# A change to a kernel

A Trainium2 kernel in raw Bass. Each change is traced through the code before it is run; then its result is given, and at the end why.

## The inputs

From the reference program:

~~~python
kernel_name = 'mk_perceiver_d2_seqx_r2_bd2e25'
~~~

The reference program's inputs, by name, type and shape:

~~~text
x: float32 [8, 64, 512]
ctx_768: float32 [8, 1601, 384]
mask_BxS_bf1: bool [8, 64]
mask_BxS2_bf1: bool [8, 1601]
L0_xattn_Wq: float32 [512, 512]
L0_xattn_Wk: float32 [384, 512]
L0_xattn_Wv: float32 [384, 512]
L0_xattn_Wout: float32 [512, 512]
L0_xattn_bout: float32 [512]
L0_attn_Wq: float32 [512, 512]
L0_attn_Wk: float32 [512, 512]
L0_attn_Wv: float32 [512, 512]
L0_ffn_router_weight: float32 [8, 512]
L0_ffn_router_bias: float32 [8]
L0_ffn_gate_up_proj: float32 [8, 512, 1024]
L0_ffn_gate_up_bias: float32 [8, 1024]
L0_ffn_down_proj: float32 [8, 512, 512]
L0_ffn_down_bias: float32 [8, 512]
L1_xattn_Wq: float32 [512, 128]
L1_xattn_Wk: float32 [384, 128]
L1_xattn_Wv: float32 [384, 512]
L1_xattn_W_film_in: float32 [512, 1024]
L1_xattn_b_film_in: float32 [1024]
L1_xattn_W_film_out: float32 [512, 1024]
L1_xattn_b_film_out: float32 [1024]
L1_xattn_g_norm_in: float32 [512]
L1_xattn_b_norm_in: float32 [512]
L1_xattn_g_norm_out: float32 [512]
L1_xattn_b_norm_out: float32 [512]
L1_xattn_g_ffn: float32 [512]
L1_xattn_b_ffn: float32 [512]
L1_xattn_W1: float32 [512, 2048]
L1_xattn_b1: float32 [2048]
L1_xattn_W2: float32 [2048, 512]
L1_xattn_b2: float32 [512]
L1_xattn_log_dt: float32 [512]
L1_xattn_A_re: float32 [512, 64]
L1_xattn_A_im: float32 [512, 64]
L1_xattn_C_re: float32 [512, 64]
L1_xattn_C_im: float32 [512, 64]
L1_xattn_D_skip: float32 [512]
L1_xattn_mod_gate: float32 []
L1_attn_Q: float32 [64, 512, 16]
L1_attn_K: float32 [64, 512, 16]
L1_attn_V: float32 [64, 512, 16]
L1_attn_W: float32 [512, 64, 16]
L1_ffn_W1: float32 [8, 512, 2048]
L1_ffn_b1: float32 [8, 2048]
L1_ffn_W2: float32 [8, 2048, 512]
L1_ffn_b2: float32 [8, 512]
L1_ffn_gate_W: float32 [512, 8]
L1_ffn_shared_W: float32 [512, 512]
L1_ffn_shared_b: float32 [512]
L1_ffn_gamma: float32 [512]
L1_ffn_beta: float32 [512]
~~~

## The kernel

This version passes the check below. Parts that the changes do not touch are left out, as marked.

~~~python
import math
from contextlib import ExitStack
from itertools import accumulate
import numpy as np
import concourse.bass as bass
from concourse import mybir
F32 = mybir.dt.float32
F32R = mybir.dt.float32r
U8 = mybir.dt.uint8
ALU = mybir.AluOpType
ACT = mybir.ActivationFunctionType
AXIS = mybir.AxisListType
P = 128
B, S, D = 8, 64, 512
TOK = B * S
TT = TOK // P
KC = D // P
CTX, CD = 1601, 384
CC = CD // P
# ... lines 20 to 25 left out
IDLE = 14
# ... lines 27 to 30 left out
class Core:
    def __init__(self, nc, ctx):
        self.nc, self.ctx = nc, ctx
        self.left_over = []
    def sb(self, ctx, name, shape, dt=F32, side="left"):
        return ctx.enter_context(self.nc.sbuf_tensor(name, list(shape), dt, side=side))
    def pb(self, ctx, name, shape, dt=F32):
        return ctx.enter_context(self.nc.psum_tensor(name, list(shape), dt))
    def sems(self, ctx, stage, names):
        made = [self.nc.alloc_semaphore(name=f"{stage}_{n}") for n in names.split()]
        ctx.callback(self.left_over.extend, made)
        return made
# ... lines 43 to 48 left out
        for semaphore in semaphores:
# ... lines 50 to 52 left out
class Norm:
    def __init__(self, core, ctx, name, src, normed, gamma=None, beta=None, side="left"):
        self.core, self.src, self.normed, self.gamma, self.beta = core, src, normed, gamma, beta
# ... lines 56 to 60 left out
        self.stats_ready, self.mv_ready, self.rstd_ready, self.normed_ready = core.sems(
            ctx, name, "stats_ready mv_ready rstd_ready normed_ready")
# ... lines 63 to 72 left out
    def inverse_deviation(self, pool):
        G = self.core.nc.gpsimd
# ... lines 75 to 95 left out
class BlockNorm(Norm):
    def feed(self, dve, t):
        V = self.core.nc.vector
        V.bn_stats(self.stats[:, t, :], self.src[:, t, :]).then_inc(self.stats_ready, 1)
        dve.wait_ge(self.stats_ready, t + 1)
        V.bn_aggr(self.mv[:, t, :], self.stats[:, t, :]).then_inc(self.mv_ready, 1)
    def begin(self, pool):
        self.core.nc.gpsimd.memset(self.half[:, :], -0.5).then_inc(self.rstd_ready, 1)
    def deviation(self, pool, t):
        G, one = self.core.nc.gpsimd, slice(t, t + 1)
        pool.wait_ge(self.mv_ready, t + 1)
        G.tensor_scalar_add(self.var[:, one], self.mv[:, t, 1:2], EPS).then_inc(self.rstd_ready, 1)
        pool.wait_ge(self.rstd_ready, 2 * t + 2)
        G.tensor_tensor(self.rstd[:, one], self.var[:, one], self.half[:, one], ALU.pow).then_inc(self.rstd_ready, 1)
# ... lines 110 to 120 left out
    def scaled(self, dve, t):
        dve.wait_ge(self.mv_ready, t + 1)
        dve.wait_ge(self.rstd_ready, 2 * t + 3)
        self.core.nc.vector.tensor_scalar(self.normed[:, t, :], self.src[:, t, :], self.mv[:, t, 0:1], self.rstd[:, t:t + 1],
                                          ALU.subtract, ALU.mult).then_inc(self.normed_ready, 1)
def norm_stage(core, name, src, normed, normed_t, ident, gamma=None, beta=None, out=None, ahead=None):
    nc = core.nc
    with ExitStack() as ctx:
        norm = Norm(core, ctx, name, src, normed, gamma, beta)
        tps = core.pb(ctx, f"{name}_tps", [P, TT, KC, P]) if normed_t is not None else None
        t_ready, = core.sems(ctx, name, "t_ready")
        with nc.Block() as block:
            if ahead is not None:
                @block.sync
                def _(sp):
                    ahead(sp)
            @block.vector
            def _(dve):
                norm.statistics(dve)
                norm.rows(dve)
                if out is not None:
                    for t in range(TT):
                        dve.wait_ge(norm.normed_ready, norm.rows_ready(t))
                        nc.vector.tensor_tensor(out[:, t, :], out[:, t, :], normed[:, t, :], ALU.add)
            @block.gpsimd
            def _(pool):
                norm.inverse_deviation(pool)
            if normed_t is not None:
                @block.tensor
                def _(pe):
                    for n in range(IDLE):
                        nc.tensor.transpose(tps[:, TT - 1, n % KC, :], ident[:, :], ident[:, :])
                    for t in range(TT):
                        pe.wait_ge(norm.normed_ready, norm.rows_ready(t))
                        for c in range(KC):
                            last = nc.tensor.transpose(tps[:, t, c, :], normed[:, t, c * P:(c + 1) * P], ident[:, :])
                        last.then_inc(t_ready, 1)
                @block.scalar
                def _(act):
# ... lines 160 to 166 stand in the diff
        qp = core.sb(ctx, "x0_qp", [P, CC, H, TOK])
        PIECE = CC * 512
        GR = -(-KT // 4)
        assert GR == -(-CTX // 512) == 4 and 4 * CD == PIECE
        groups = [(4 * g, min(KT, 4 * g + 4)) for g in range(GR)]
        columns = [(512 * n, min(512 * n + 512, CTX)) for n in range(GR)]
        chunks = [(400 * n, 400 * n + 400 if n < GR - 1 else CTX) for n in range(GR)]
        PIECES = 2 * GR
        filters = FilterTiles(core, ctx, k, (xn, xt), w)
        stage = core.sb(ctx, "x0_stage", [P, 2, PIECE])
        in0, in1, in2, in3, wv_in, x_in = core.sems(ctx, "x0", "in0 in1 in2 in3 wv_in x_in")
# ... lines 178 to 184 stand in the diff
                return slots[n][:, 0:CC * (b - a)].rearrange("p (c n) -> p c n", c=CC)
            a, b = groups[n - GR]
            return slots[n - GR][0:P if b < KT else LAST, 0:(b - a) * CD].rearrange("p (t n) -> p t n", n=CD)
        def load(sp, b, n):
            slot = staged(n)
            if n < GR:
                lo, hi = columns[n]
                sp.dma_start(slot, w["ctxT"][bass.ds(b, 1), :, lo:hi].rearrange("b (c p) n -> p (b c) n", p=P)
                             ).then_inc(piece_in[n], 16)
            else:
# ... lines 195 to 200 left out
                sp.dma_start(slot, source).then_inc(piece_in[n - GR], 16)
        both = ctx.enter_context(ExitStack())
        EVEN = CTX + CTX % 2
        WIDE = CD + 2
        N_UNITS = B * H // 2
        R = H // 2
# ... lines 207 to 212 stand in the diff
                "inv_ready t_ready pth_ready pt_ready o_ready o_scaled ot_ready ot_stored")
        def turned(u, g):
            return s_ps[:, g, :] if u == N_UNITS - 1 else t_ps[:, g % 2, :]
        def piece(n):
            if n < GR:
                a, b = columns[n]
                return staged(n), cxt[:, 0, :, a:b], cxt[:, 1, :, a:b]
            a, b = groups[n - GR]
            rows = P if b < KT else LAST
            return staged(n), cx[0:rows, 0, a:b, 0:CD], cx[0:rows, 1, a:b, 0:CD]
        def low_key(dve, b, n):
            slot, high, low = piece(n)
            dve.wait_ge(high_ready, b * PIECES + n + 1)
            nc.vector.tensor_tensor(low, slot, high.bitcast(F32), ALU.subtract).then_inc(lowt_ready, 1)
        def high_part(act, b, n):
            slot, high, _ = piece(n)
            act.wait_ge(piece_in[n % GR], b * 32 + (16 if n < GR else 32))
            nc.scalar.copy(high, slot).then_inc(high_ready, 1)
        def queries(pool, u):
            b, r = u // R, u % R
            if u >= 2:
                pool.wait_ge(s_ready, (u - 1) * GR)
            source = qp[:, :, 2 * r:2 * r + 2, b * S:(b + 1) * S]
            high, low = (qs[:, u % 2, part, :, :].rearrange("p c (h s) -> p c h s", h=2) for part in range(2))
            if u >= 1:
                pool.wait_ge(qs_ready, u)
# ... lines 239 to 275 stand in the diff
                        if n >= 4:
                            pe.wait_ge((even_used, odd_used)[half], n // 2 - 1)
                        nc.tensor.matmul(ps[:, 4 + n % 4, :], wkt[lo:lo + DH, pair, c * P:(c + 1) * P],
                                         qt[lo:lo + DH, pair, :], start=True, stop=True
# ... lines 280 to 324 stand in the diff
                    for b in range(B):
                        for n in range(GR):
# ... lines 327 to 329 left out
                        for n in range(0 if b else 2, GR):
                            sp.wait_ge(lowt_ready, b * GR + n + 1)
# ... lines 332 to 334 left out
                    sp.dma_start(x[:, :, :], w["x"].rearrange("(t p) n -> p t n", p=P)).then_inc(x_in, 16)
                @block.gpsimd
                def _(pool):
                    nc.gpsimd.tensor_scalar(cx[:, 0, :, CD:CD + 1], ident[:, 0:KT].rearrange("p (t n) -> p t n", n=1), 0.0, 1.0,
                                            ALU.mult, ALU.add).then_inc(pad_ready, 1)
                    nc.gpsimd.tensor_scalar(cx[:, 1, :, CD:CD + 1], ident[:, 0:KT].rearrange("p (t n) -> p t n", n=1), 0.0, None,
                                            ALU.mult).then_inc(pad_ready, 1)
                    nc.gpsimd.tensor_scalar(cx[:, :, :, CD + 1:WIDE], ident[:, 0:2 * KT].rearrange("p (a t n) -> p a t n", a=2, n=1), 0.0, None,
                                            ALU.mult).then_inc(pad_ready, 1)
                    filters.table(pool)
                    def low_values(b):
                        for g in range(GR):
# ... lines 347 to 353 stand in the diff
                            queries(pool, u + 2)
                        if u % R == R - 1 and u // R + 1 < B:
                            pool.wait_ge(o_ready, (u + 1) * GR)
# ... lines 357 to 377 stand in the diff
                            pe.wait_ge(exp_ready, u + 1)
                        if u * GR + g >= 2 and u < N_UNITS - 1:
                            pe.wait_ge(pt_ready, u * GR + g - 1)
                        for t in range(a, b):
                            rows = P if t < KT - 1 else LAST
                            last = nc.tensor.transpose(turned(u, g)[0:rows, (t - a) * P:(t - a + 1) * P],
                                                       pr[:, t * P:t * P + rows], ident[:, :])
                        last.then_inc(t_ready, 1)
# ... lines 386 to 391 stand in the diff
                                    turn(u + 1, n)
                            if u % R == 0:
# ... lines 394 to 401 left out
                    def turn_out(u):
# ... lines 403 to 405 left out
                        for c in range(CC):
# ... lines 407 to 418 stand in the diff
                            turn_out(u - 1)
                    turn_out(N_UNITS - 1)
                @block.vector
                def _(dve):
# ... lines 423 to 440 stand in the diff
                        dve.wait_ge(pth_ready, u * GR + g + 1)
# ... lines 442 to 448 stand in the diff
                        final = u == N_UNITS - 1
                        if not final:
                            low_weights(u, 0)
                        if slot >= 5 and not final:
                            filters.product(dve, (0, 2, 3)[slot - 5], 0)
                        if not final:
                            low_weights(u, 1)
                        if slot >= 5 and not final:
# ... lines 457 to 463 stand in the diff
                        if slot == 0:
                            filters.multiples(dve, i)
                            filters.turns(dve)
                        if slot == 1:
# ... lines 468 to 489 left out
                        nc.vector.reciprocal(inv[:, u % 2:u % 2 + 1], o_ps[:, CD:CD + 1]).then_inc(inv_ready, 1)
# ... lines 491 to 493 left out
                        nc.vector.tensor_scalar(o[:, u % 2, :], o_ps[:, 0:CD], inv[:, u % 2:u % 2 + 1], None,
# ... lines 495 to 515 stand in the diff
                        after = u // R + 1 if u // R + 1 < B else None
                        for g, (a, b) in enumerate(groups):
                            rows = P if b < KT else LAST
                            act.wait_ge(t_ready, u * GR + g + 1)
                            if u >= 1:
                                act.wait_ge(o_ready, (u - 1) * GR + g + 1)
                            nc.scalar.copy(pt[0:rows, 0, a:b, :],
                                           turned(u, g)[0:rows, 0:(b - a) * P].rearrange("p (t n) -> p t n", n=P)
                                           ).then_inc(pth_ready, 1)
                            if after and u % R == R - 2 and g >= 1:
# ... lines 526 to 532 stand in the diff
                            filters.magnitudes(act, u // 8)
                        if u % 8 == 2:
# ... lines 535 to 546 left out
        with ExitStack() as c2:
# ... lines 548 to 552 left out
            wout_in, bout_in, a_ready, at_ready, y_ready, xb_ready, x_ready = core.sems(
# ... lines 554 to 558 left out
                def _(sp):
                    sp.dma_start(wout[:, :, :], w["L0_xattn_Wout"].rearrange("(c p) n -> p c n", p=P)).then_inc(wout_in, 16)
                    sp.dma_start(bout[:, :], bcast(w["L0_xattn_bout"])).then_inc(bout_in, 16)
                    after.load(sp)
                @block.gpsimd
                def _(pool):
                    norm.begin(pool)
                    for t in range(TT - 1):
                        norm.deviation(pool, t)
# ... lines 568 to 586 left out
                def _(act):
                    for m in range(KC):
                        act.wait_ge(a_ready, m + 1)
                        nc.scalar.copy(at[:, m, :], a_ps[:, m, :]).then_inc(at_ready, 1)
# ... lines 591 to 608 left out
class SelfWeights:
# ... lines 610 to 616 left out
    def load(self, sp):
        w = self.w
        for slot, name, s in ((0, "L0_attn_Wq", self.in_q), (1, "L0_attn_Wk", self.in_k)):
            sp.dma_start(self.wqk[:, slot, :, :], w[name].rearrange("(c p) n -> p c n", p=P)).then_inc(s, 16)
        for a, name in enumerate(("rope_cos", "rope_sin")):
            sp.dma_start(self.tables[:, a, :, :], w[name].rearrange("(c p) n -> p c n", p=P)).then_inc(self.in_tab, 16)
        sp.dma_start(self.wv[:, :, :], w["L0_attn_Wv"].rearrange("(c p) n -> p c n", p=P)).then_inc(self.in_v, 16)
        sp.dma_start(self.mask[:, :], w["mask_L0"]).then_inc(self.in_mask, 16)
def self_attention_L0(core, x, xn, ident, weights, norm, sent, back):
    nc = core.nc
    HALF = KC // 2
    PARTS = ((0, 0), (1, 0), (0, 1))
# ... lines 629 to 631 left out
    with ExitStack() as ctx:
# ... lines 633 to 638 left out
        pr = core.sb(ctx, "s0_pr", [P, TT, P])
# ... lines 640 to 642 left out
        ps = core.pb(ctx, "s0_ps", [P, 8, 512])
        tps = ps[:, 4:8, :].rearrange("p t (c n) -> p t c n", c=KC)
        zero_ready, zeroed, t_ready, xh_ready, xl_ready, wh_ready, wl_ready, vh_ready, vl_ready = core.sems(
            ctx, "s0w", "zero_ready zeroed t_ready xh_ready xl_ready wh_ready wl_ready vh_ready vl_ready")
        qk_ready, prod_ready, rot_ready, v_ready, v_copied, s_ready, sm_ready, max_ready, exp_ready, inv_ready, p_ready, pt_ready, y_ready = \
# ... lines 648 to 657 left out
            def _(sp):
                sp.wait_ge(zero_ready, 1)
                for scratch in (sent, back):
                    sp.dma_start(scratch.rearrange("(t p) n -> p t n", p=P), zero[:, :].unsqueeze(1).broadcast_to([P, scratch.shape[0] // P, D])
                                 ).then_inc(zeroed, 16)
                sp.wait_ge(zeroed, 32)
            @block.gpsimd
            def _(pool):
                norm.deviation(pool, TT - 1)
                nc.gpsimd.memset(zero[:, :], 0.0).then_inc(zero_ready, 1)
# ... lines 668 to 789 left out
class Mixture:
    def __init__(self, core, ctx, name, route_w, route_b, w):
        E = EXPERTS
# ... lines 793 to 795 left out
        self.before = core.sb(ctx, f"{name}_before", [P, P])
# ... lines 797 to 803 left out
    def load(self, sp):
        sp.dma_start(self.wr[:, :, :], self.route_w.rearrange("(c p) n -> p c n", p=P)).then_inc(self.w_in, 16)
        if self.route_b is not None:
            sp.dma_start(self.br[:, :], bcast(self.route_b)).then_inc(self.w_in, 16)
        sp.dma_start(self.before[:, :], self.w["before"]).then_inc(self.before_in, 16)
        sp.dma_start(self.numbers[:, :], self.w["numbers"]).then_inc(self.before_in, 16)
class ExpertWeights:
    def __init__(self, core, ctx, name, up_w, up_b, down_w, down_b, up_rows=None):
# ... lines 812 to 818 left out
        c_in0, c_in1, w1_in0, w1_in1, w2_in0, w2_in1, b1_in0, b1_in1, rows_in0, rows_in1 = core.sems(
            ctx, f"{name}w", "c_in0 c_in1 w1_in0 w1_in1 w2_in0 w2_in1 b1_in0 b1_in1 rows_in0 rows_in1")
        self.c_in = (c_in0, c_in1)
        self.w1_in, self.w2_in, self.b1_in, self.rows_in = (w1_in0, w1_in1), (w2_in0, w2_in1), (b1_in0, b1_in1), (rows_in0, rows_in1)
# ... lines 823 to 825 left out
    def bias(self, e):
# ... lines 827 to 840 left out
class Shared:
# ... lines 842 to 844 left out
        self.rows = core.sb(ctx, "m1_rows", [P, 3, D])
        self.w_in, = core.sems(ctx, "m1s", "w_in")
    def load(self, sp):
        sp.dma_start(self.ws[:, :, :], self.w["L1_ffn_shared_W"].rearrange("(c p) n -> p c n", p=P)).then_inc(self.w_in, 16)
        for n, k in enumerate(("L1_ffn_shared_b", "L1_ffn_gamma", "L1_ffn_beta")):
            sp.dma_start(self.rows[:, n, :], bcast(self.w[k])).then_inc(self.w_in, 16)
def experts(core, name, x, xn, xt, acc, chosen, weights, shared, hidden, gated, normalise, sent, back, out, begun=None):
    nc = core.nc
    E = EXPERTS
# ... lines 854 to 858 left out
    w1_in, w2_in, b1_in, rows_in = weights.w1_in, weights.w2_in, weights.b1_in, weights.rows_in
# ... lines 860 to 870 left out
    with ExitStack() as ctx:
        sc = core.sb(ctx, f"{name}_sc", [P, TT, 2 * E])
        pb = core.sb(ctx, f"{name}_pb", [P, TT, E])
# ... lines 874 to 900 left out
        norm = begun or Norm(core, ctx, f"{name}_n", x, xn)
        last_norm = Norm(core, ctx, f"{name}_l", acc, acc) if shared else None
        ps = core.pb(ctx, f"{name}_ps", [P, 8, 512])
        tps = ps[:, 0:TT, :].rearrange("p t (c n) -> p t c n", c=KC)
        l_ps, n_ps, c_ps, g_ps, o_ps = ps[:, 0, 0:TT * E], ps[:, 1, 0:TT * E], ps[0:E, 2, 0:P], ps[0:1, 3, 0:E], ps[:, 2, 256:256 + E]
        first_ps = ps[:, 0, :].rearrange("p (c n) -> p c n", c=KC)
        a_ps = ps[:, 0:TT, :]
        s_ps = ps[:, 4:8, :]
# ... lines 909 to 912 left out
        t_ready, xt_ready, l_ready, steps, exp_ready, gate_ready, picked_ready, taken_ready, c_ready, \
            count_ready, padded_ready, n_ready, o_ready, ones_ready, hot_ready, row_ready, rows_sent, most_ready = core.sems(
                ctx, f"{name}r", "t_ready xt_ready l_ready steps exp_ready gate_ready picked_ready taken_ready "
                "c_ready count_ready padded_ready n_ready o_ready ones_ready hot_ready row_ready rows_sent most_ready")
        x_in, x_ready, xg_ready, up_ready, h_ready, down_ready, y_ready, y_out, all_out, w1_free, w2_free, half_taken, bias_added, \
            parts, sig_ready, back_in0, back_in1, back_in2, back_in3, sum_ready = core.sems(
# ... lines 919 to 926 stand in the diff
        back_in = (back_in0, back_in1, back_in2, back_in3)
        yg = w1[:, 0, :, :].rearrange("p c n -> p (c n)")[:, 0:KEPT * TT * D].rearrange("p (k t n) -> p k t n", k=KEPT, t=TT)
# ... lines 929 to 1494 left out
        weights = ExpertWeights(core, ctx, "e0", w["L0_ffn_gate_up_proj"], w["L0_ffn_gate_up_bias"],
                                w["L0_ffn_down_proj"], w["L0_ffn_down_bias"])
# ... lines 1497 to 1501 left out
        shared = Shared(core, ctx, w)
        weights = ExpertWeights(core, ctx, "e1", w["L1_ffn_W1"], w["L1_ffn_b1"], w["L1_ffn_W2"], w["L1_ffn_b2"],
                                w["L1_ffn_b1_rows"])
        experts(core, "e1", x, xn, xt, acc, chosen, weights, shared, 2048, False, True, sent, back, out, norm)
class AttentionWeights:
    R = 4
# ... lines 1508 to 1511 left out
        self.norm = BlockNorm(core, ctx, "n8", x, xn)
# ... lines 1513 to 1518 left out
    def load(self, sp):
        for slot, name, s in ((0, "L1_attn_Q", self.in_q), (1, "L1_attn_K", self.in_k)):
            sp.dma_start(self.wqk[:, slot, :, :], self.w[name].rearrange("(c p) n -> p c n", p=P)).then_inc(s, 16)
def self_attention_L1(core, x, ident, w, weights, norm):
# ... lines 1523 to 1525 left out
    G = 4
    NG = H // G
    U = TT * NG
    AHEAD = 3
    R = weights.R
    PARTS = ((0, 0), (1, 0), (0, 1))
# ... lines 1532 to 1543 left out
        pr = core.sb(ctx, "s1_pr", [P, AHEAD, G, P])
# ... lines 1545 to 1551 left out
        ps = core.pb(ctx, "s1_ps", [P, 8, 512])
# ... lines 1553 to 1565 left out
            def _(sp):
                sp.dma_start(wv[:, :, :], w["L1_attn_V"].rearrange("(c p) n -> p c n", p=P)).then_inc(in_v, 16)
                for j in range(2):
                    sp.dma_start(mask[:, j * P:(j + 1) * P], w["mask_L1"]).then_inc(in_m, 16)
                sp.wait_ge(vl_ready, 2)
                sp.dma_start(wz[:, :, :], w["L1_attn_W"].rearrange("(c p) n -> p c n", p=P)).then_inc(in_z, 16)
# ... lines 1572 to 1673 left out
                def exponent(u):
                    act.wait_ge(max_ready, u + 1)
                    for k in range(G):
                        one = pr[:, u % AHEAD, k, :]
                        last = nc.scalar.activation(one, one, ACT.Exp, bias=red[:, u % AHEAD, 0, k:k + 1],
                                                    accum_out=red[:, u % AHEAD, 1, k:k + 1])
                    last.then_inc(exp_ready, 1)
# ... lines 1681 to 1707 left out
            def _(pool):
                norm.begin(pool)
                for t in range(TT - 1):
                    norm.deviation(pool, t)
# ... lines 1712 to 1797 left out
    R = S // STEP
# ... lines 1799 to 1804 left out
        self.core, self.k, self.w = core, k, w
        N, R, STEP = self.N, self.R, self.STEP
        self.par = core.sb(ctx, "k_par", [P, 4, KC, N])
        self.dts = core.sb(ctx, "k_dts", [P, KC])
        self.mult = core.sb(ctx, "k_mult", [P, 2 * R])
        self.dta = core.sb(ctx, "k_dta", [P, 2, N])
        self.mag = core.sb(ctx, "k_mag", [P, 2 * R, N])
        self.pw, self.both = (s[:, :, :].rearrange("p t n -> p (t n)").rearrange("p (a m n) -> p a m n", a=2, n=N)
                              for s in scratch)
# ... lines 1814 to 1818 left out
    def load(self, sp):
        sp.dma_start(self.dts[:, :], self.w["L1_xattn_log_dt"]).then_inc(self.k_in, 16)
        for n, name in enumerate(("A_re", "A_im", "C_re", "C_im")):
            sp.dma_start(self.par[:, n, :, :], self.w[f"L1_xattn_{name}"].rearrange("(c p) n -> p c n", p=P)).then_inc(self.k_in, 16)
# ... lines 1823 to 1844 left out
        mult = self.mult[:, :].unsqueeze(2).broadcast_to(shape)
# ... lines 1846 to 1908 left out
        V, R, STEP = self.core.nc.vector, self.R, self.STEP
# ... lines 1910 to 1937 left out
        self.turned = core.sb(right, "x1_cxt", [P, PAIR, CC, CTX], side="right")
        self.queries = core.sb(left, "x1_qp", [P, CC, 4, TOK])
# ... lines 1940 to 1944 left out
        wv, bf, rows, dft, inverse, tm, mg = (flat[:, a:b] for a, b in zip(starts, starts[1:]))
        self.wv = wv.rearrange("p (c n) -> p c n", c=CC)
        self.bf = bf.rearrange("p (a n) -> p a n", a=2)
        self.rows = rows.rearrange("p (a n) -> p a n", a=3)
# ... lines 1949 to 1980 left out
        after = AttentionWeights(core, hold, w, x, xn)
        feed_forward(core, x, xn, xt, y, ident, forward, after, norm)
    return after
def top_attention(core, normalise, k, xn, xt, c_t, ct, spec_k, mix, ident, w):
    nc = core.nc
    H, DH, TOP = 4, 32, 32
    HALVES = H // 2
    TAKEN = -3e38
    with ExitStack() as ctx:
        qp, cxt = mix.queries, mix.turned
        wq = core.sb(ctx, "x1_wq", [P, KC, H * DH])
        wkt = core.sb(ctx, "x1_wkt", [P, CD])
# ... lines 1993 to 1996 left out
        qs = core.sb(ctx, "x1_qs", [P, HALVES, CC, P])
# ... lines 1998 to 2009 left out
        norm = Norm(core, ctx, "n4", xn, xt, gamma=mix.rows[:, 0, :], beta=mix.rows[:, 1, :])
# ... lines 2011 to 2038 left out
        s_ps = core.pb(ctx, "x1_s_ps", [P, 4 * 512])
# ... lines 2040 to 2097 left out
                def queries():
                    pe.wait_ge(early_even, HALVES)
                    pe.wait_ge(early_odd, HALVES)
                    for n in range(H * CC):
                        h, c = 2 * (n // (2 * CC)) + n % 2, n % (2 * CC) // 2
                        if n >= 4:
                            pe.wait_ge(query_used, n - 3)
                        nc.tensor.matmul(query_place(n), wkt[h * DH:(h + 1) * DH, c * P:(c + 1) * P], qt[h * DH:(h + 1) * DH, :],
                                         start=True, stop=True).then_inc(query_ready, 1)
# ... lines 2107 to 2227 left out
                def exponent(b, r):
                    unit, j = b * HALVES + r, b % PAIR
                    act.wait_ge(steps, unit * PASSES + 2)
                    nc.scalar.mul(red[:, r, 0:1], best[:, r, 0:1], -1.0).then_inc(neg_ready, 1)
                    act.wait_ge(neg_ready, unit + 1)
                    nc.scalar.activation(sc[:, j, r, :], sc[:, j, r, :], ACT.Exp, bias=red[:, r, 0:1])
# ... lines 2234 to 2296 left out
                def queries(b, r):
                    if b == 1:
                        pool.wait_ge(query_used, (r + 1) * 2 * CC)
                    pool.wait_ge(s_ready, (b - 1) * HALVES + r + 1)
                    nc.gpsimd.tensor_copy(qs[:, r, :, :].rearrange("p c (h s) -> p c h s", h=2),
                                          qp[:, :, 2 * r:2 * r + 2, b * S:(b + 1) * S]).then_inc(qs_ready, 1)
# ... lines 2303 to 2392 left out
    R = 6
    GROUPS = 4
    PARTS = ((0, 0), (1, 0), (0, 1))
# ... lines 2396 to 2400 left out
        ps = core.pb(ctx, "mx_ps", [P, 8, 512])
# ... lines 2402 to 2412 left out
            def _(sp):
                forward.load_up(sp)
# ... lines 2415 to 2505 left out
        self.core, self.src, self.normed, self.by_act = core, src, normed, by_act
# ... lines 2507 to 2572 left out
        ps = core.pb(ctx, "mx_ps2", [P, 8, 512])
        sp_ready, spec_ready, y_ready, scaled = core.sems(ctx, "mx", "sp_ready spec_ready y_ready scaled")
        with nc.Block() as block:
            @block.sync
            def _(sp):
                forward.load_down(sp)
# ... lines 2579 to 2619 left out
            def _(act):
                norm.act_total(act, 0)
                norm.act_total(act, 1)
                norm.act_squares(act, 0)
                norm.act_squares(act, 1)
            @block.gpsimd
            def _(pool):
                norm.pool_half(pool)
                for t in range(2):
                    norm.pool_minus(pool, t)
                for t in range(2):
                    norm.pool_rstd(pool, t)
# ... lines 2632 to 2637 left out
        bias = core.sb(ctx, "ff_b2", [P, D], side="right")
        spare = turned[:, :, :, :].rearrange("p a c n -> p (a c n)")[:, 2048 // P * D:2048 // P * D + 2 * D].rearrange("p (c n) -> p c n", n=D)
        self.rows = (bias[:, :], spare[:, 0, :], spare[:, 1, :])
# ... lines 2641 to 2653 left out
def feed_forward(core, x, xn, xt, y, ident, forward, after, norm):
    nc = core.nc
    FC, R = 2048 // P, after.R
    LATE = R
    PARTS = ((0, 0), (1, 0), (0, 1))
    w1, w2, b1, rows, columns = forward.w1, forward.w2, forward.b1, forward.rows, forward.columns
    with ExitStack() as ctx:
# ... lines 2661 to 2664 left out
        ps = core.pb(ctx, "ff_ps", [P, 8, 512])
# ... lines 2666 to 2671 left out
        tps = ps[:, 0:TT, :].rearrange("p t (c n) -> p t c n", c=KC)
# ... lines 2673 to 2678 left out
        with nc.Block() as block:
            @block.sync
            def _(sp):
                after.load(sp)
# ... lines 2683 to 2789 left out
            def _(dve):
# ... lines 2791 to 2842 left out
                def block_next(t):
# ... lines 2844 to 2846 left out
                    dve.wait_ge(x_done, t + 1)
                    following.feed(dve, t)
                def next_low(t):
                    dve.wait_ge(nh_ready, t + 1)
                    here = xs[:, :, :, t * P:(t + 1) * P]
                    V.tensor_tensor(here[:, 1, :, :], turned(t), here[:, 0, :, :].bitcast(F32), ALU.subtract).then_inc(nl_ready, 1)
# ... lines 2853 to 2859 left out
                dve.wait_ge(turn_ready, TT - 1)
# ... lines 2861 to 2863 left out
def build_program(nc, w, out):
    with ExitStack() as ctx:
        core = Core(nc, ctx)
        x = core.sb(ctx, "x", [P, TT, D])
        xn = core.sb(ctx, "xn", [P, TT, D])
# ... lines 2869 to 2887 stand in the diff
        with ExitStack() as hold:
            weights = cross_attention_L1(core, norm("n3"), hold, x, xn, xt, k, ident, w)
            norm_e1 = BlockNorm(core, ctx, "e1_n", x, xn, side="right")
            self_attention_L1(core, x, ident, w, weights, norm_e1)
# ... lines 2892 to 2961 left out
~~~

## The check

Each version is built for the chip and then run in the instruction-level simulator with its race detector on. The run must end, and the outputs must be finite and agree with the reference within bounds. A version can fail by a data race, a semaphore race, a deadlock, NaN or inf, wrong values, a read of memory that it has not written, or a refusal by the build. The simulator fills memory that was never written with NaN and refuses most reads of bytes that still belong to an earlier tile.

## Change 1, to the kernel above

~~~diff
--- before.py
+++ after.py
@@ -160,7 +160,7 @@
                     for t in range(TT):
                         act.wait_ge(t_ready, t + 1)
                         nc.scalar.copy(normed_t[:, :, t * P:(t + 1) * P], tps[:, t, :, :])
-def cross_attention_L0(core, normalise, hold, x, xn, xt, k, ident, w):
+def cross_attention_L0(core, hold, x, xn, xt, k, ident, w):
     nc = core.nc
     H, DH = 8, 64
     with ExitStack() as ctx:
@@ -178,7 +178,7 @@
         wv = stage[:, 0, :].rearrange("p (c n) -> p c n", c=CC)
         piece_in = (in0, in1, in2, in3)
         lent = x[:, :, :].rearrange("p t n -> p (t n)")
-        slots = (lent[:, 0:PIECE], stage[:, 0, :], stage[:, 1, :], lent[:, PIECE:TT * D])
+        slots = (stage[:, 0, :], stage[:, 1, :], lent[:, 0:PIECE], lent[:, PIECE:TT * D])
         def staged(n):
             if n < GR:
                 a, b = columns[n]
@@ -207,6 +207,11 @@
         PARTS = ((0, 0), (1, 0), (0, 1))
         cxt = core.sb(both, "x0_cxt", [P, 2, CC, EVEN], F32R)
         qs = core.sb(both, "x0_qs", [P, 2, 2, CC, P], F32R)
+        pr = core.sb(both, "x0_pr", [P, CTX])
+        nmost = core.sb(both, "x0_nmost", [P, 2])
+        nmax = core.sb(both, "x0_nmax", [P, 2])
+        ps = core.pb(both, "x0_ps", [P, 8, 512])
+        s_ps, t_ps, o_ps, ot_ps = ps[:, 0:GR, :], ps[:, GR:GR + 2, :], ps[:, 6, :], ps[:, 7, :]
         pad_ready, high_ready, lowt_ready, low_ready, qh_ready, qs_ready, s_ready, most_ready, max_ready, exp_ready, inv_ready, \
             t_ready, pth_ready, pt_ready, o_ready, o_scaled, ot_ready, ot_stored = core.sems(
                 both, "x0", "pad_ready high_ready lowt_ready low_ready qh_ready qs_ready s_ready most_ready max_ready exp_ready "
@@ -239,37 +244,88 @@
             nc.gpsimd.tensor_copy(high, source).then_inc(qh_ready, 1)
             pool.wait_ge(qh_ready, u + 1)
             nc.gpsimd.tensor_tensor(low, source, high.bitcast(F32), ALU.subtract).then_inc(qs_ready, 1)
+        def scores(pe, u, n):
+            a, b = chunks[n]
+            if n == 0:
+                pe.wait_ge(qs_ready, u + 1)
+                if u >= 1:
+                    pe.wait_ge(exp_ready, u)
+            if u % R == 0:
+                pe.wait_ge(lowt_ready, u // R * GR + n + 1)
+            b += b % 2
+            for m, (p, q) in enumerate(PARTS):
+                for c in range(CC):
+                    last = nc.tensor.matmul(s_ps[:, n, 0:b - a], qs[:, u % 2, p, c, :], cxt[:, q, c, a:b],
+                                            start=(m + c == 0), stop=(m + c == len(PARTS) + CC - 2))
+            last.then_inc(s_ready, 1)
+        def row_max(dve, u):
+            dve.wait_ge(s_ready, (u + 1) * GR)
+            if u >= 2:
+                dve.wait_ge(exp_ready, u - 1)
+            nc.vector.reduce_max(nmost[:, u % 2:u % 2 + 1], s_ps[:, :, 0:400], AXIS.XY, negate=True).then_inc(most_ready, 1)
+            dve.wait_ge(most_ready, u + 1)
+            nc.vector.scalar_tensor_tensor(nmax[:, u % 2:u % 2 + 1], s_ps[:, GR - 1, 400:401], -1.0, nmost[:, u % 2:u % 2 + 1],
+                                           ALU.mult, ALU.min).then_inc(max_ready, 1)
+        def exponent(act, u):
+            act.wait_ge(max_ready, u + 1)
+            if u >= 1:
+                act.wait_ge(t_ready, u * GR)
+            nc.scalar.activation(pr[:, 0:GR * 400].rearrange("p (g n) -> p g n", g=GR), s_ps[:, :, 0:400], ACT.Exp,
+                                 bias=nmax[:, u % 2:u % 2 + 1])
+            nc.scalar.activation(pr[:, GR * 400:CTX], s_ps[:, GR - 1, 400:401], ACT.Exp,
+                                 bias=nmax[:, u % 2:u % 2 + 1]).then_inc(exp_ready, 1)
         with ExitStack() as c2:
             wq = core.sb(c2, "x0_wq", [P, KC, D])
             wkt = core.sb(c2, "x0_wkt", [P, KC, CD])
             qt = core.sb(c2, "x0_qt", [P, KC, TOK])
-            wq_in, q_ready, qt_ready, even_ready, even_used, odd_ready, odd_used = core.sems(
-                c2, "x0", "wq_in q_ready qt_ready even_ready even_used odd_ready odd_used")
+            norm = BlockNorm(core, c2, "n0", x, xn)
+            ident_in, turn_ready, xt_ready, wq_in, wk_in, q_ready, qt_ready, even_ready, even_used, odd_ready, odd_used = core.sems(
+                c2, "x0", "ident_in turn_ready xt_ready wq_in wk_in q_ready qt_ready even_ready even_used odd_ready odd_used")
+            rows_in = core.sems(c2, "x0", "rows_in0 rows_in1 rows_in2 rows_in3")
+            tps = ps[:, 4:8, :].rearrange("p t (c n) -> p t c n", c=KC)
+            EARLY = 2 * 2 * CC
             with nc.Block() as block:
                 @block.sync
                 def _(sp):
+                    rows = w["x"].rearrange("(t p) n -> p t n", p=P)
+                    for t in range(TT):
+                        sp.dma_start(x[:, t, :], rows[:, t, :]).then_inc(rows_in[t], 16)
+                    sp.dma_start(ident[:, :], w["ident"]).then_inc(ident_in, 16)
                     sp.dma_start(wq[:, :, :], w["L0_xattn_Wq"].rearrange("(c p) n -> p c n", p=P)).then_inc(wq_in, 16)
-                    sp.dma_start(wkt[:, :, :], w["L0_xattn_WkT"].rearrange("(c p) n -> p c n", p=P)).then_inc(wq_in, 16)
-            normalise()
-            ps = core.pb(c2, "x0_ps", [P, 8, 512])
-            with nc.Block() as block:
-                @block.sync
-                def _(sp):
-                    for n in range(GR):
-                        load(sp, 0, n)
+                    load(sp, 0, 0)
+                    sp.dma_start(wkt[:, :, :], w["L0_xattn_WkT"].rearrange("(c p) n -> p c n", p=P)).then_inc(wk_in, 16)
+                    load(sp, 0, 1)
+                    sp.wait_ge(norm.normed_ready, TT)
+                    load(sp, 0, 2)
+                    load(sp, 0, 3)
                     filters.load(sp)
                     for n in range(2):
                         sp.wait_ge(lowt_ready, n + 1)
                         load(sp, 0, GR + n)
                 @block.tensor
                 def _(pe):
-                    pe.wait_ge(wq_in, 32)
+                    pe.wait_ge(ident_in, 16)
+                    for n in range(IDLE):
+                        nc.tensor.transpose(tps[:, TT - 1, n % KC, :], ident[:, :], ident[:, :])
+                    for t in range(TT):
+                        pe.wait_ge(norm.normed_ready, t + 1)
+                        for c in range(KC):
+                            last = nc.tensor.transpose(tps[:, t, c, :], xn[:, t, c * P:(c + 1) * P], ident[:, :])
+                        last.then_inc(turn_ready, 1)
+                    pe.wait_ge(wq_in, 16)
+                    pe.wait_ge(xt_ready, TT)
                     for m in range(KC):
                         for c in range(KC):
                             last = nc.tensor.matmul(ps[:, m, :], wq[:, c, m * P:(m + 1) * P], xt[:, c, :],
                                                     start=(c == 0), stop=(c == KC - 1))
                         last.then_inc(q_ready, 1)
+                    pe.wait_ge(wk_in, 16)
                     for n in range(H * CC):
+                        if n == EARLY:
+                            pe.wait_ge(pad_ready, 1)
+                            pe.wait_ge(qt_ready, KC)
+                            for g in range(GR):
+                                scores(pe, 0, g)
                         pair, c, half = n // 2 // CC, n // 2 % CC, n % 2
                         lo = half * DH
                         pe.wait_ge(qt_ready, pair + 1)
@@ -280,45 +336,53 @@
                                          ).then_inc((even_ready, odd_ready)[half], 1)
                 @block.scalar
                 def _(act):
+                    for t in range(TT):
+                        act.wait_ge(turn_ready, t + 1)
+                        nc.scalar.copy(xt[:, :, t * P:(t + 1) * P], tps[:, t, :, :]).then_inc(xt_ready, 1)
+                    high_part(act, 0, 0)
+                    high_part(act, 0, 1)
                     for m in range(KC):
                         act.wait_ge(q_ready, m + 1)
                         nc.scalar.mul(qt[:, m, :], ps[:, m, :], DH ** -0.5).then_inc(qt_ready, 1)
-                        if m in (1, 2):
-                            high_part(act, 0, m - 1)
+                        if m < 2:
+                            high_part(act, 0, m + 2)
                     for n in range(H * CC // 2):
+                        if n == EARLY // 2 + 2:
+                            exponent(act, 0)
                         act.wait_ge(even_ready, n + 1)
                         nc.scalar.copy(qp[:, n % CC, n // CC * 2, :], ps[:, 4 + n % 2 * 2, :]).then_inc(even_used, 1)
                 @block.vector
                 def _(dve):
-                    low_key(dve, 0, 0)
-                    low_key(dve, 0, 1)
+                    for t in range(TT):
+                        dve.wait_ge(rows_in[t], 16)
+                        norm.feed(dve, t)
+                        if t:
+                            norm.scaled(dve, t - 1)
+                    norm.scaled(dve, TT - 1)
+                    for n in range(GR):
+                        low_key(dve, 0, n)
                     for n in range(H * CC // 2):
+                        if n == EARLY // 2:
+                            row_max(dve, 0)
                         dve.wait_ge(odd_ready, n + 1)
                         nc.vector.tensor_copy(qp[:, n % CC, n // CC * 2 + 1, :], ps[:, 5 + n % 2 * 2, :]).then_inc(odd_used, 1)
                 @block.gpsimd
                 def _(pool):
+                    norm.begin(pool)
+                    for t in range(TT):
+                        norm.deviation(pool, t)
+                    pool.wait_ge(ident_in, 16)
                     nc.gpsimd.tensor_scalar(cxt[:, :, :, CTX:EVEN], ident[:, 0:2 * CC].rearrange("p (a c n) -> p a c n", a=2, n=1), 0.0, None,
                                             ALU.mult).then_inc(pad_ready, 1)
-                    pool.wait_ge(lowt_ready, 2)
-                    for n in range(2, GR):
-                        slot, high, _ = piece(n)
-                        pool.wait_ge(piece_in[n], 16)
-                        nc.gpsimd.tensor_copy(high, slot).then_inc(high_ready, 1)
-                    pool.wait_ge(even_used, CC)
-                    pool.wait_ge(odd_used, CC)
-                    queries(pool, 0)
+                    for u in range(2):
+                        pool.wait_ge(even_used, (u + 1) * CC)
+                        pool.wait_ge(odd_used, (u + 1) * CC)
+                        queries(pool, u)
         with ExitStack() as c2:
             cx = core.sb(c2, "x0_cx", [P, 2, KT, WIDE], F32R)
-            pr = core.sb(c2, "x0_pr", [P, CTX])
             pt = core.sb(c2, "x0_pt", [P, 2, KT, P], F32R)
             o = core.sb(c2, "x0_o", [P, 2, CD])
-            nmost = core.sb(c2, "x0_nmost", [P, 2])
-            nmax = core.sb(c2, "x0_nmax", [P, 2])
             inv = core.sb(c2, "x0_inv", [P, 2])
-            s_ps = core.pb(c2, "x0_s_ps", [P, GR, 512])
-            t_ps = core.pb(c2, "x0_t_ps", [P, 2, 512])
-            o_ps = core.pb(c2, "x0_o_ps", [P, 512])
-            ot_ps = core.pb(c2, "x0_ot_ps", [P, 512])
             with nc.Block() as block:
                 @block.sync
                 def _(sp):
@@ -347,7 +411,6 @@
                             slot, high, low = piece(GR + g)
                             pool.wait_ge(high_ready, b * PIECES + GR + g + 1)
                             nc.gpsimd.tensor_tensor(low, slot, high.bitcast(F32), ALU.subtract).then_inc(low_ready, 1)
-                    queries(pool, 1)
                     low_values(0)
                     for u in range(N_UNITS):
                         if u + 2 < N_UNITS:
@@ -357,21 +420,6 @@
                             low_values(u // R + 1)
                 @block.tensor
                 def _(pe):
-                    pe.wait_ge(pad_ready, 4)
-                    def scores(u, n):
-                        a, b = chunks[n]
-                        if n == 0:
-                            pe.wait_ge(qs_ready, u + 1)
-                            if u >= 1:
-                                pe.wait_ge(exp_ready, u)
-                        if u % R == 0:
-                            pe.wait_ge(lowt_ready, u // R * GR + n + 1)
-                        b += b % 2
-                        for m, (p, q) in enumerate(PARTS):
-                            for c in range(CC):
-                                last = nc.tensor.matmul(s_ps[:, n, 0:b - a], qs[:, u % 2, p, c, :], cxt[:, q, c, a:b],
-                                                        start=(m + c == 0), stop=(m + c == len(PARTS) + CC - 2))
-                        last.then_inc(s_ready, 1)
                     def turn(u, g):
                         a, b = groups[g]
                         if g == 0:
@@ -386,6 +434,8 @@
                     def weigh(u):
                         if u >= 1:
                             pe.wait_ge(o_scaled, u)
+                        else:
+                            pe.wait_ge(pad_ready, 4)
                         for g, (a, b) in enumerate(groups):
                             if u == N_UNITS - 2 and g == GR - 1:
                                 for n in range(GR):
@@ -407,12 +457,10 @@
                             last = nc.tensor.transpose(ot_ps[:, c * P:(c + 1) * P], o[:, u % 2, c * P:(c + 1) * P],
                                                        ident[:, :])
                         last.then_inc(ot_ready, 1)
-                    for n in range(GR):
-                        scores(0, n)
                     for u in range(N_UNITS):
                         for g in range(GR):
                             if u + 1 < N_UNITS:
-                                scores(u + 1, g)
+                                scores(pe, u + 1, g)
                                 turn(u, g)
                         weigh(u)
                         if u >= 1:
@@ -423,18 +471,8 @@
                     def low_keys(b):
                         for n in range(GR):
                             low_key(dve, b, n)
-                    low_key(dve, 0, 2)
-                    low_key(dve, 0, 3)
                     dve.wait_ge(filters.dt_ready, 1)
                     dve.wait_ge(filters.table_ready, 2 * filters.R)
-                    def row_max(u):
-                        dve.wait_ge(s_ready, (u + 1) * GR)
-                        if u >= 2:
-                            dve.wait_ge(exp_ready, u - 1)
-                        nc.vector.reduce_max(nmost[:, u % 2:u % 2 + 1], s_ps[:, :, 0:400], AXIS.XY, negate=True).then_inc(most_ready, 1)
-                        dve.wait_ge(most_ready, u + 1)
-                        nc.vector.scalar_tensor_tensor(nmax[:, u % 2:u % 2 + 1], s_ps[:, GR - 1, 400:401], -1.0, nmost[:, u % 2:u % 2 + 1],
-                                                       ALU.mult, ALU.min).then_inc(max_ready, 1)
                     def low_weights(u, g):
                         a, b = groups[g]
                         rows = P if b < KT else LAST
@@ -442,7 +480,6 @@
                         nc.vector.tensor_tensor(pt[0:rows, 1, a:b, :],
                                                 turned(u, g)[0:rows, 0:(b - a) * P].rearrange("p (t n) -> p t n", n=P),
                                                 pt[0:rows, 0, a:b, :].bitcast(F32), ALU.subtract).then_inc(pt_ready, 1)
-                    row_max(0)
                     for u in range(N_UNITS):
                         i, slot = u // 8, u % 8
                         after = u // R + 1
@@ -457,7 +494,7 @@
                             filters.product(dve, (0, 2, 3)[slot - 5], 1)
                         low_weights(u, 2)
                         if u + 1 < N_UNITS:
-                            row_max(u + 1)
+                            row_max(dve, u + 1)
                         low_weights(u, GR - 1)
                         if u % R == R - 2 and after < B:
                             low_keys(after)
@@ -495,21 +532,12 @@
                                                 ALU.mult).then_inc(o_scaled, 1)
                 @block.scalar
                 def _(act):
-                    def exponent(u):
-                        act.wait_ge(max_ready, u + 1)
-                        if u >= 1:
-                            act.wait_ge(t_ready, u * GR)
-                        nc.scalar.activation(pr[:, 0:GR * 400].rearrange("p (g n) -> p g n", g=GR), s_ps[:, :, 0:400], ACT.Exp,
-                                             bias=nmax[:, u % 2:u % 2 + 1])
-                        nc.scalar.activation(pr[:, GR * 400:CTX], s_ps[:, GR - 1, 400:401], ACT.Exp,
-                                             bias=nmax[:, u % 2:u % 2 + 1]).then_inc(exp_ready, 1)
                     def store_out(u):
                         b, r = u // R, u % R
                         act.wait_ge(ot_ready, u + 1)
                         nc.scalar.copy(qp[:, :, 2 * r:2 * r + 2, b * S:(b + 1) * S],
                                        ot_ps[:, 0:CC * P].rearrange("p (c h s) -> p c h s", c=CC, h=2)).then_inc(ot_stored, 1)
                     filters.step_sizes(act)
-                    exponent(0)
                     for n in range(GR, PIECES):
                         high_part(act, 0, n)
                     for u in range(N_UNITS):
@@ -526,7 +554,7 @@
                                 act.wait_ge(s_ready, (u + 1) * GR + g + 1)
                                 high_part(act, after, g - 1)
                         if u + 1 < N_UNITS:
-                            exponent(u + 1)
+                            exponent(act, u + 1)
                         if after and u % R == R - 2:
                             high_part(act, after, GR - 1)
                         if u % 8 == 1:
@@ -919,8 +947,8 @@
                 ctx, name, "x_in x_ready xg_ready up_ready h_ready down_ready y_ready y_out all_out w1_free w2_free half_taken "
                 "bias_added parts sig_ready back_in0 back_in1 back_in2 back_in3 sum_ready")
         s_ready, b_ready, g_ready, half_ready, shifted, x_done, x_out = core.sems(
-            ctx, f"{name}s", "s_ready b_ready g_ready half_ready shifted x_done x_out")
-        added, smooth, turned = core.sems(ctx, f"{name}m", "added smooth turned")
+            ctx, f"{name}s", "s_ready b_ready g_ready half_ready shifted x_done x_out") if shared else [None] * 7
+        added, smooth, turned = core.sems(ctx, f"{name}m", "added smooth turned") if not gated else [None] * 3
         final_made, final_out, final_in, wanted_in, wanted_ready, final_hot, final_sum0, final_sum1, final_sum2, final_sum3 = core.sems(
             ctx, f"{name}f", "final_made final_out final_in wanted_in wanted_ready final_hot final_sum0 final_sum1 final_sum2 final_sum3")
         final_sum = (final_sum0, final_sum1, final_sum2, final_sum3)
@@ -2869,19 +2897,12 @@
         xt = core.sb(ctx, "xt", [P, KC, TOK])
         k = core.sb(ctx, "k", [P, KC, S])
         ident = core.ident = core.sb(ctx, "ident", [P, P])
-        x_in, = core.sems(ctx, "io", "x_in")
         sent = nc.dram_tensor("sent", (TILES * P, D), F32, kind="Internal").ap()
         back = nc.dram_tensor("back", (TILES * P + P, D), F32, kind="Internal").ap()
-        with nc.Block() as block:
-            @block.sync
-            def _(sp):
-                sp.dma_start(x[:, :, :], w["x"].rearrange("(t p) n -> p t n", p=P)).then_inc(x_in, 16)
-                sp.dma_start(ident[:, :], w["ident"]).then_inc(x_in, 16)
-                sp.wait_ge(x_in, 32)
         def norm(name):
             return lambda ahead=None: norm_stage(core, name, x, xn, xt, ident, ahead=ahead)
         with ExitStack() as hold:
-            weights, norm_s0 = cross_attention_L0(core, norm("n0"), hold, x, xn, xt, k, ident, w)
+            weights, norm_s0 = cross_attention_L0(core, hold, x, xn, xt, k, ident, w)
             self_attention_L0(core, x, xn, ident, weights, norm_s0, sent, back)
         moe_L0(core, x, xn, xt, w, sent, back)
         core.clear()
~~~

### Trace

1. Hunks in order.
   - `cross_attention_L0` loses `normalise`.
   - `slots` is permuted to (stage 0, stage 1, lent 0:1536, lent 1536:2048).
   - `pr`, `nmost`, `nmax` and an 8-bank `ps` move into `both`. Its views are s_ps on banks 0-3, t_ps on 4-5, o_ps on 6 and ot_ps on 7.
   - `scores`, `row_max` and `exponent` are hoisted.
   - The first c2 merges the x load, norm n0, the transposes, the Q and K products and unit 0's scores and exponent into one Block.
   - The second c2 drops its own PSUM, `queries(pool, 1)`, low_key 2 and 3, `row_max(0)`, `exponent(0)` and scores(0). The `pad_ready` 4 wait moves to `weigh(0)`.
   - `experts` makes ten semaphores conditional.
   - `build_program` loses the x/ident load.

2. Slots: does every piece fit? Columns 0-2 need 3·512 = 1536 elements, the size of stage 0, stage 1 and lent[0:1536]. Piece 3 has 65 columns, 195 elements, and piece 7 has one tile of 384; both fit in the 512 elements of lent[1536:2048]. `wv` aliases stage 0, now slot 0 instead of slot 1. The waits before its late load are left out. A wait that released old slot 1 by `low_ready` also covers slot 0, because `low_values` runs g = 0 before g = 1 on Pool. The x reload needed slot 3 before and still does. The printed lines give no overlap.

3. Loading over x: `load(sp, 0, 2)` and `load(sp, 0, 3)` write x's bytes. They follow `sp.wait_ge(norm.normed_ready, TT)`. `scaled` is the last reader of each row and increments once, so 4 means all four reads are complete. Each bn_stats read precedes its own bn_aggr through `stats_ready`, and that precedes `scaled` through `mv_ready`. Loads 0 and 1 go to stage, which has no earlier user. The row DMAs are ordered through `rows_in[t]`, one semaphore each. Closed.

4. Norm counts: `begin` gives rstd_ready 1. deviation(0) adds (2) and waits 2, then pow gives 3; `scaled(0)` waits 3. For t = 3, add gives 8 and pow 9, and `scaled(3)` waits 9. DVE runs feed 0, feed 1, scaled 0 and so on to scaled 3. Pool needs only `mv_ready`, so there is no cycle.

5. Transposes: the PE waits `ident_in`, runs the 14 idle ones into bank 7, then writes bank 4+t after normed_ready t+1. ACT copies bank 4+t after turn_ready t+1, while the PE is on a later bank. The Q matmuls wait `xt_ready` TT and `wq_in` 16 and fill banks 0-3. The K products reuse banks 4-7 behind that same `xt_ready` wait, so ACT has finished with those banks.

6. K products: H*CC = 24, EARLY = 12. The bank is 4+n%4. n = 4 waits even_used 1, index 0 on bank 4 released. n = 11 waits odd_used 4, index 3 on bank 7 released. n = 12 first runs scores(0, 0..3). Do these overwrite banks ACT still reads? `pe.wait_ge(qt_ready, KC)` says all four Q banks were copied.

7. Can the PE deadlock in those scores? They need qs_ready 1, pad_ready 1 and lowt_ready 1..4. qs_ready 1 needs even_used 3 and odd_used 3. ACT serves even indices 0-7 before `exponent(act, 0)` at 8; DVE serves odd 0-5 before `row_max` at 6. The PE has issued six of each before the scores. lowt_ready 4 needs high_part 0-3, the last after m = 1 on ACT, and pieces 2 and 3 need only normed_ready 4. All precede the product copies in program order. The PE then passes n = 12 (even_used 5), n = 14 (6) and n = 16 (7, ACT index 6, before its exponent). n = 17 needs odd_used 7, which follows row_max, which needs s_ready 4, already given. No cycle.

8. `queries(pool, u)`: unit 0 reads heads 0-1, written by indices 0-2 of each parity (count 3). Unit 1 reads heads 2-3, indices 3-5 (count 6). ACT and DVE write other heads at the same time, so the bytes are disjoint. qs slots 0 and 1 differ. In the second Block `queries(pool, 2)` waits s_ready 4, after scores(0) has read slot 0.

9. Pieces and semaphores: `high_ready` is now incremented by ACT alone, 1 to 4, in order. `low_key` waits n+1. SP refills slot 0 after lowt_ready 1, slot 1 after 2. `piece_in[0]` can reach 32 only after high_part's wait for 16, since the refill depends on it. The second Block expects high_ready 5 upward and lowt_ready 3 and 4; both hold.

10. Pad column: chunk 3 runs 1200:1602, and column 1601 is written by the Pool op under pad_ready 1. The `cx` pads supply 2, 3 and 4. Does anything read them before the moved wait? The removed wait stood before scores, which read `qs` and `cxt` but not `cx`; `weigh(0)` waits 4 first. Closed.

11. Exponent and banks: row_max reads banks 0-3 after s_ready 4; the activations follow max_ready 1. Meanwhile the PE writes 4-7, ACT's own copies use 4 and 6, and DVE's use 5 and 7. In the second Block scores(1) waits exp_ready 1 and qs_ready 2. Its t_ps, o_ps and ot_ps reuse banks 4-7 after the first Block has ended, and all product copies were in that Block.

12. Space: the first c2 holds 8192 + 6144 + 8192 bytes plus small norm tiles; the second holds 40144 + 13312 + 3072 + 8. With `pr` (6404) under both, the second remains the peak, as before. PSUM: `ps` takes all 8 banks until `both` closes. The close before the later stage's `a_ps` would lie in left-out lines; `both` is entered as its own ExitStack, separate from ctx, so an early close is available.

13. Semaphores: the L0 stage trades x_in, norm_stage's five and seven (13) for 4 + 11 + 4 = 19, six more. If e0 is gated and unshared, `experts` gives back ten. The e1 call passes `shared` and gated False, so it keeps all ten. Whether e0's body touches a name now None is in left-out lines.

14. Filters: `pw` and `both` of FilterTiles alias xn and xt. `filters.load` writes only `dts` and `par`, and the printed `filters.table(pool)` comes in the second Block, after the Q matmuls have read xt. The `norm` name was already bound in this function for `norm.begin(pool)`, so the later stage has its own binding.

15. Weighing: no printed line yields a fault. The riskiest new access is the scores of unit 0 written into banks 0-3 amid the K products; `pe.wait_ge(qt_ready, KC)` closes it, and the count walk of step 7 excludes a cycle. What remains is the unseen release of `both` and the None semaphores. The forecast is that the version will pass.

Verdict before the run: it passes the check (chance of passing: 84 in 100).

### Result

The version passed the check. It also gave the right result on a Trainium2 chip.

## Why change 1 passed

A near version failed with a semaphore race:

~~~text
SemaphoreRace: DVE (I-296) waits for semaphore $107 x0_in0 >= 16, which can be met by SP (I-52) (incremented it to 16) and also by SP (I-58) (incremented it to 32): on hardware the wait may pass after either.
~~~

From that version to this one:

~~~diff
--- before.py
+++ after.py
@@ -232,5 +232,5 @@
         def high_part(act, b, n):
             slot, high, _ = piece(n)
-            act.wait_ge(piece_in[n % GR], b * 32 + (32 if n < GR else 48))
+            act.wait_ge(piece_in[n % GR], b * 32 + (16 if n < GR else 32))
             nc.scalar.copy(high, slot).then_inc(high_ready, 1)
         def queries(pool, u):
@@ -282,4 +282,5 @@
             ident_in, turn_ready, xt_ready, wq_in, wk_in, q_ready, qt_ready, even_ready, even_used, odd_ready, odd_used = core.sems(
                 c2, "x0", "ident_in turn_ready xt_ready wq_in wk_in q_ready qt_ready even_ready even_used odd_ready odd_used")
+            rows_in = core.sems(c2, "x0", "rows_in0 rows_in1 rows_in2 rows_in3")
             tps = ps[:, 4:8, :].rearrange("p t (c n) -> p t c n", c=KC)
             EARLY = 2 * 2 * CC
@@ -289,5 +290,5 @@
                     rows = w["x"].rearrange("(t p) n -> p t n", p=P)
                     for t in range(TT):
-                        sp.dma_start(x[:, t, :], rows[:, t, :]).then_inc(piece_in[t], 16)
+                        sp.dma_start(x[:, t, :], rows[:, t, :]).then_inc(rows_in[t], 16)
                     sp.dma_start(ident[:, :], w["ident"]).then_inc(ident_in, 16)
                     sp.dma_start(wq[:, :, :], w["L0_xattn_Wq"].rearrange("(c p) n -> p c n", p=P)).then_inc(wq_in, 16)
@@ -354,5 +355,5 @@
                 def _(dve):
                     for t in range(TT):
-                        dve.wait_ge(piece_in[t], 16)
+                        dve.wait_ge(rows_in[t], 16)
                         norm.feed(dve, t)
                         if t:
~~~

The weak place is the row-0 load of `x`. SP issues four row DMAs, then `ident` and `wq`, and then `load(sp, 0, 0)`, with no wait before that load. In the near version row 0 and that load both incremented `piece_in[0]`, whose semaphore is `in0`. `dve.wait_ge(piece_in[t], 16)` could therefore be met by either DMA. The message says so: `x0_in0 >= 16`, met by I-52 (to 16) and also by I-58 (to 32). From SP's order these are likely the row-0 load and `load(sp, 0, 0)`.

In this version `.then_inc(rows_in[t], 16)` gives each row its own semaphore with a single increment, and `high_part` waits for 16 or 32 instead of 32 or 48. `piece_in[0]` goes past 16 only after `sp.wait_ge(lowt_ready, n + 1)`. That wait follows `low_key`, which follows `high_part`'s wait for 16.

The rule comes from the message: a wait meant for one DMA must not also be able to be met by another DMA that is in flight with it. The Trainium skill's DMA page gives the chip side: two in-flight DMAs sharing a semaphore can fill the count before the first has landed. The near version on a chip: not run.

The trace in hindsight. The forecast was right. Step 3 decided it, with "The row DMAs are ordered through `rows_in[t]`, one semaphore each". Step 9 closed the sharing of `piece_in[0]` through the chain from `high_part` to the refill.

Recounted: 13 semaphores become 19; the waits at n = 16 and 17 are for 7; `cx` takes 40144 bytes.

Step 2 (the `wv` load), step 12 (closing `both`), step 13 (e0's body) and step 14 (the later `norm` binding) rested on left-out lines or a guess. The pass settles these doubts for the check, and the chip gave the right result too. Step 15 named the scores as the riskiest access; the near version broke at the row loads.

To carry over. When loads move into a Block that issues further DMAs without a wait, check for each semaphore whether a later DMA can increment it before the wait on the earlier one has passed. If it can, and that wait does not count the later DMA too, give the earlier DMA its own semaphore or hold the later one behind that wait.
